# A change to a kernel

A Trainium2 kernel in Tile. Each change is traced through the code before it is run; then its result is given, and at the end why.

## The inputs

From the reference program:

~~~python
kernel_name = 'mk_seq_postln_d1_jaxref_r8_f17f9a'
_drawn_inputs = setup_inputs
def setup_inputs(seed: int=0):
    np.random.seed(seed)
    _w = jnp.asarray
    def _L0_attn_setup():
        import jax, jax.numpy as jnp
        import numpy as np
        H, KV, HD, HID = (32, 8, 128, 512)
        THETA, FACTOR, HI_FF, LO_FF, ORIG_MAX = (500000.0, 8.0, 4.0, 1.0, 1024)
        def _llama3_inv_freq():
            inv = 1.0 / THETA ** (np.arange(0, HD, 2, dtype=np.float64) / HD)
            wavelen = 2.0 * np.pi / inv
            low_wl = ORIG_MAX / LO_FF
            high_wl = ORIG_MAX / HI_FF
            smooth = (ORIG_MAX / wavelen - LO_FF) / (HI_FF - LO_FF)
            scaled = np.where(wavelen > low_wl, inv / FACTOR, inv)
            mid = (wavelen <= low_wl) & (wavelen >= high_wl)
            scaled = np.where(mid, (1 - smooth) * inv / FACTOR + smooth * inv, scaled)
            return scaled.astype(np.float32)
        def _rope_cos_sin(T):
            inv = _llama3_inv_freq()
            pos = np.arange(T, dtype=np.float32)
            freqs = pos[:, None] * inv[None, :]
            emb = np.concatenate([freqs, freqs], axis=-1)
            return (jnp.asarray(np.cos(emb)), jnp.asarray(np.sin(emb)))
        def _rotate_half(x):
            x1, x2 = jnp.split(x, 2, axis=-1)
            return jnp.concatenate([-x2, x1], axis=-1)
        key = jax.random.key(seed)
        ks = jax.random.split(key, 5)
        s = 1.0 / np.sqrt(HID)
        return {'x': jax.random.normal(ks[0], (1, 256, HID), jnp.float32), 'wq': jax.random.normal(ks[1], (HID, H * HD), jnp.float32) * s, 'wk': jax.random.normal(ks[2], (HID, KV * HD), jnp.float32) * s, 'wv': jax.random.normal(ks[3], (HID, KV * HD), jnp.float32) * s, 'wo': jax.random.normal(ks[4], (H * HD, HID), jnp.float32) * s}
    _L0_attn_in = _L0_attn_setup()
    def _L0_ffn_setup():
        import jax, jax.numpy as jnp
        import numpy as np
        RMS_EPS = 1e-05
        key = jax.random.key(seed)
        k1, k2, k3, k4 = jax.random.split(key, 4)
        B, S, H, I = (1, 256, 512, 1792)
        x = jax.random.normal(k1, (B, S, H), dtype=jnp.float32)
        ln_w = jnp.ones((H,), dtype=jnp.float32)
        gate_w = jax.random.normal(k2, (I, H), dtype=jnp.float32) * 0.02
        up_w = jax.random.normal(k3, (I, H), dtype=jnp.float32) * 0.02
        down_w = jax.random.normal(k4, (H, I), dtype=jnp.float32) * 0.02
        return {'x': x, 'ln_w': ln_w, 'gate_w': gate_w, 'up_w': up_w, 'down_w': down_w}
    _L0_ffn_in = _L0_ffn_setup()
    _d = {'L0_attn_x': _L0_attn_in['x'], 'L0_attn_wq': _L0_attn_in['wq'], 'L0_attn_wk': _L0_attn_in['wk'], 'L0_attn_wv': _L0_attn_in['wv'], 'L0_attn_wo': _L0_attn_in['wo'], 'L0_ffn_ln_w': _L0_ffn_in['ln_w'], 'L0_ffn_gate_w': _L0_ffn_in['gate_w'], 'L0_ffn_up_w': _L0_ffn_in['up_w'], 'L0_ffn_down_w': _L0_ffn_in['down_w']}
    _x0 = _d['L0_attn_x']
    _d['L0_attn_x'] = jax.random.normal(jax.random.fold_in(jax.random.key(seed), 1), (1, 1024, 512), dtype=_x0.dtype)
    del _x0
    return _d
def setup_inputs(seed=0):
    import zlib
    import numpy as np
    out = dict(_drawn_inputs(seed))
    spreads = {'L0_ffn_ln_w': (1.0, 0.2)}
    factors = {}
    for name, (base, spread) in spreads.items():
        noise = np.random.default_rng([zlib.crc32(name.encode()), seed]).standard_normal(out[name].shape)
        drawn = base * np.exp(spread * noise) if base else spread * noise
        out[name] = jnp.asarray(drawn.astype(out[name].dtype))
    for name, factor in factors.items():
        out[name] = (out[name] * factor).astype(out[name].dtype)
    return out
~~~

## The kernel

This version passes the check below. Parts that the changes do not touch are left out, as marked.

~~~python
import math
from collections import deque
from contextlib import ExitStack
import concourse.bass as bass
import concourse.tile as tile
from concourse import mybir
from concourse._compat import with_exitstack
from concourse.masks import make_identity
F32 = mybir.dt.float32
BF16 = mybir.dt.bfloat16
AF = mybir.ActivationFunctionType
ALU = mybir.AluOpType
AX = mybir.AxisListType
PSUM = bass.MemoryType.PSUM
P = 128
T = 1024
HID = 512
OH = HID // 2
HEADS = 32
KV = 8
HD = 128
REP = HEADS // KV
INNER = 1792
NT = T // P
NC = HID // P
NI = INNER // P
W = 512
Q = 32
B = P // Q
EPS = 1e-5
MASKED = 3.0e38
ORDER = [7, 1, 5, 3, 4, 2, 6, 0]
REGION = 10
TURNED = 8
ISSUED = 12
LANDED = 3
NORMED = 4
STATISTICS = 1
FACTORS = 3
TURN = 0.5
COPY = 5
PAIR = 7
HEAVY = 33 + 36 + NT // 2 * PAIR
HELD = 1
KEPT = PAIR
PLAIN = [0, 1, KV * REP // 2 - 1]
BY = {0: 12, KV - 1: 3}
MOST = 2.5
STEP = 3.5
LAG = 7
EARLIER = 0
LEAST = 2
# ... lines 53 to 69 left out
):
    nc = tc.nc
    scale = 1.0 / math.sqrt(HD)
    def pool(name, bufs, **kw):
        return ctx.enter_context(tc.tile_pool(name=name, bufs=bufs, **kw))
    const = pool("const", 1)
    small = pool("small", 6)
    wide = pool("wide", 1)
    qp = pool("qp", 1)
    wp = pool("wp", 12)
    cp = pool("cp", 9)
    ps_s = pool("ps_s", 2, space=PSUM)
    ps_m = pool("ps_m", 4, space=PSUM)
    def matmul(*args, **kw):
        tc.keep_in_program_order(nc.tensor.matmul(*args, **kw))
    def turn(dst, src):
        tc.keep_in_program_order(nc.tensor.transpose(dst, src, ident))
    def pair(name):
        return ps_s.tile([P, 2 * W], F32, tag="pair", name=name)
    def mbank(name):
        return ps_m.tile([P, W], F32, tag="mbank", name=name)
    def stat(tag, name):
        return small.tile([P, 1], F32, tag=tag, name=name)
    def rows(name):
        return wp.tile([P, W], F32, tag="w", name=name)
    def piece(name):
        return cp.tile([P, T], F32, tag="c", name=name)
    x_in, sums, res = x, [], [None] * NT
    for k in range(NT // 2):
        t = const.tile([P, 7, OH], F32, tag=f"sums{k}", name=f"sums{k}")
# ... lines 100 to 103 left out
    ident = const.tile([P, P], F32, tag="ident", name="ident")
    make_identity(nc, ident)
    eps = const.tile([P, 2], F32, tag="eps", name="eps")
    nc.gpsimd.memset(eps[:, 0:1], EPS)
    nc.gpsimd.memset(eps[:, 1:2], EPS * EPS)
    lnw = const.tile([P, NC], F32, tag="lnw", name="lnw")
    mvs = const.tile([P, NT, 2], F32, tag="mvs", name="mvs")
    rs = const.tile([P, 2, NT], F32, tag="rs", name="rs")
    def statistics(i, mv, name):
        parts = small.tile([P, 6], F32, tag="bn", name=f"{name}_bn{i}")
        nc.vector.bn_stats(parts, res[i])
        nc.vector.bn_aggr(mv, parts)
    with ExitStack() as att:
        ap = att.enter_context(tc.tile_pool(name="ap", bufs=2))
        xy = att.enter_context(tc.tile_pool(name="xy", bufs=1))
        mask = xy.tile([P, T], BF16, tag="mask", name="mask")
# ... lines 120 to 130 left out
        blocks = wide.tile([P, 7, NC // 2, W], F32, tag="wide", name="blocks")
# ... lines 132 to 134 left out
        xs, ys = (
            xy.tile([P, REGION * B * P], F32, tag=n, name=n) for n in ("turned", "moved")
        )
        wvs, wks, wqs, wos, sums_of = {}, {}, {}, {}, {}
        def load_wv(g):
            if g == KV:
                return
            t = rows(f"wv{g}").rearrange("p (c f) -> p c f", c=NC)
            src = wv[:, g * HD : (g + 1) * HD]
            nc.sync.dma_start(t, src.rearrange("(c p) f -> p c f", p=P))
            wvs[g] = t
        def load_wk(g):
            if g == KV:
                return
            t = ap.tile([P, NC, HD], F32, tag="wk", bufs=1, name=f"wk{g}")
            src = wk[:, g * HD : (g + 1) * HD]
            nc.sync.dma_start(t, src.rearrange("(c p) f -> p c f", p=P))
            nc.gpsimd.tensor_scalar(t, t, -scale, 1.0, ALU.mult, ALU.mult)
            wks[g] = t
        def load_wq(n):
            if n >= HEADS:
                return
            t = rows(f"wq{n}").rearrange("p (c f) -> p c f", c=NC)
            src = wq[:, n * HD : (n + 1) * HD]
            nc.sync.dma_start(t, src.rearrange("(c p) f -> p c f", p=P))
            wqs[n] = t
        def weigh(n):
            if 2 * n >= HEADS or n in PLAIN:
                return
            a, b = wqs[2 * n], wqs[2 * n + 1]
            b11, b21, b12, b22 = a[:, :2], a[:, 2:], b[:, :2], b[:, 2:]
            t = ap.tile([P, 3, NC // 2, HD], F32, tag="uq", bufs=1, name=f"uq{n}")
            u1, u2, u4, u3 = t[:, 0], t[:, 1], t[:, 2], b12
            nc.gpsimd.tensor_tensor(u1, b12, b11, ALU.subtract)
            nc.gpsimd.tensor_tensor(u3, b22, b12, ALU.subtract)
            nc.gpsimd.tensor_tensor(u2, b22, u1, ALU.subtract)
            nc.gpsimd.tensor_tensor(u4, b21, u2, ALU.subtract)
            sums_of[n] = b11, b21, b22, u1, u2, u3, u4
        def difference(w):
            nc.gpsimd.tensor_tensor(w[:, 2:], w[:, 2:], w[:, :2], ALU.subtract)
        def operands(w, even):
            x1, x2 = (s1, a22) if even else (a11, a12)
            return [(w[:, c], (x1 if c < 2 else x2)[:, c % 2]) for c in range(NC)]
        def load_wo(g):
            blocks = {}
            for r in range(2):
                for c in range(2):
                    t = rows(f"wo{g}_{r}{c}").rearrange("p (h f) -> p h f", h=2)
                    h0 = (g * REP + 2 * r) * HD
                    src = wo[h0 : h0 + 2 * HD, c * OH : (c + 1) * OH]
                    nc.sync.dma_start(t, src.rearrange("(h p) f -> p h f", p=P))
                    blocks[r, c] = t
            wos[g] = [blocks[k] for k in ((0, 0), (0, 1), (1, 0), (1, 1))]
            if 0 < g < KV - 1:
                weigh_wo(g)
        def weigh_wo(g):
            b11, b12, b21, b22 = wos[g]
            u1, u2, u4 = (
                rows(f"{n}_{g}").rearrange("p (h f) -> p h f", h=2)
                for n in ("u1", "u2", "u4")
            )
            u3 = b12
            nc.gpsimd.tensor_tensor(u1, b12, b11, ALU.subtract)
            nc.gpsimd.tensor_tensor(u3, b22, b12, ALU.subtract)
            nc.gpsimd.tensor_tensor(u2, b22, u1, ALU.subtract)
            nc.gpsimd.tensor_tensor(u4, b21, u2, ALU.subtract)
            wos[g] = (b11, b21, b22), (u1, u2, u3, u4)
        def load_x(k):
            for n in range(2):
                i = ORDER[2 * k + n]
                to = sums[k][:, 2:4, :] if n else sums[k][:, 1:7:5, :]
                src = x_in[i * P : (i + 1) * P, :]
                nc.sync.dma_start(to, src.rearrange("p (n f) -> p n f", n=2))
        def begin_sums(k):
            a1, _, _, a5, a6, a7, a3 = (sums[k][:, n, :] for n in range(7))
            nc.gpsimd.memset(a1, 0.0)
            nc.gpsimd.memset(sums[k][:, 4:6, :], 0.0)
            nc.gpsimd.tensor_tensor(a3, a3, a5, ALU.subtract)
        def load_block(queue_of, block, half, c):
            queue_of.dma_start(
                block[:, c % 2], x_t[c * P : (c + 1) * P, half * W : (half + 1) * W]
            )
# ... lines 217 to 238 left out
        kTs, vs = {}, {}
        held_q = qp.tile([P, 3, T // 2 // Q, REP, Q], F32, tag="q", name="queries")
        def queries(g, even):
            return held_q[:, (2 * g + even) % 3]
        nc.vector.tensor_tensor(s1, a21, a22, ALU.add)
        current = added = None
        def values(g, even):
            if g not in vs:
                vs[g] = piece(f"v{g}").rearrange("p (j f) -> p j f", j=NT)
            pv = mbank(f"v_ps{g}_{even}")
            for j in range(NT // 2):
                for c, (w, x) in enumerate(operands(wvs[g], even)):
                    matmul(
                        pv[:, j * HD : (j + 1) * HD],
                        lhsT=x[:, j * P : (j + 1) * P],
                        rhs=w,
                        start=(c == 0),
                        stop=(c == NC - 1),
                    )
                if j == NT // 2 - 1:
                    nc.scalar.copy(
                        vs[g][:, 1 - even :: 2, :], pv.rearrange("p (j f) -> p j f", f=HD)
                    )
                    if even:
                        load_wv(g + 1)
                    else:
                        with tc.issue_after(added.ins):
                            difference(wvs[g])
                yield NC * HD / W
        def alike(t, dst):
            return t.rearrange("p (n q) -> p n q", q=dst.shape[-1])
        def rotate(dst, src, even, name):
            nonlocal added
            ts = slice(even * W, (even + 1) * W)
            b = ap.tile([P, W], F32, tag="rope_b", name=f"{name}_b{even}")
            def swapped():
                for to, of in ((slice(0, 64), slice(64, P)), (slice(64, P), slice(0, 64))):
                    nc.vector.tensor_tensor(
                        alike(b, dst)[to], src[of], alike(sin[:, ts], dst)[of], ALU.mult
                    )
            nc.vector.tensor_tensor(dst, src, alike(cos[:, ts], dst), ALU.mult)
            swapped()
            added = nc.gpsimd.tensor_tensor(dst, dst, alike(b, dst), ALU.add)
        chores = deque(), deque()
        def rotate_later(dst, even, name):
            ts = slice(even * W, (even + 1) * W)
            b = []
            def half(to, of):
                if not b:
                    b.append(ap.tile([P, W], F32, tag="rope_b", name=f"{name}_b{even}"))
                nc.vector.tensor_tensor(
                    alike(b[0], dst)[to], dst[of], alike(sin[:, ts], dst)[of], ALU.mult
                )
            def whole():
                nc.vector.tensor_tensor(dst, dst, alike(cos[:, ts], dst), ALU.mult)
                nc.gpsimd.tensor_tensor(dst, dst, alike(b[0], dst), ALU.add)
            low, high = slice(0, 64), slice(64, P)
            chores[even].extend([lambda: half(low, high), lambda: half(high, low), whole])
        def chore(behind=None):
            nonlocal current
            if current is None:
                current = next((c for c in chores if c), None)
            if current is None:
                return False
            with tc.issue_after(behind) if behind is not None else ExitStack():
                current.popleft()()
            if len(current) % 3 == 0:
                current = None
            return True
        def project(dst, w, even, name, diff=True):
            ps = mbank(f"{name}_ps{even}")
            for c, (w_c, x_c) in enumerate(operands(w, even)):
                matmul(ps, lhsT=w_c, rhs=x_c, start=(c == 0), stop=(c == NC - 1))
                if c < NC - 1:
                    yield 1
            rotate(dst, alike(ps, dst), even, name)
            if not even and diff:
                difference(w)
            yield 1
        def project_keys(g, even):
            if g not in kTs:
                kTs[g] = piece(f"kT{g}")
            dst = kTs[g].rearrange("p (n q) -> p n q", q=P)[:, 1 - even :: 2, :]
            yield from project(dst, wks[g], even, f"k{g}")
            if even and g > 0:
                load_wk(g + 1)
        def project_queries(g, head, even):
            dst = queries(g, even)[:, :, head, :]
            yield from project(dst, wqs[g * REP + head], even, f"q{g}_{head}", g > 0)
            if even and head % 2:
                for h in (head - 1, head):
                    load_wq((g + 1) * REP + h)
                weigh((g * REP + head) // 2 + 1)
        def project_two(g, n):
            b11, b21, b22, u1, u2, u3, u4 = sums_of[g * 2 + n]
            u = f"{g}_{n}"
            v = ap.tile([P, W], F32, tag="v", bufs=1, name=f"qv{u}")
            c11, c12, c21, c22 = (
                queries(g, even)[:, :, 2 * n + h, :] for even in range(2) for h in range(2)
            )
            v_q = alike(v, c11)
            ps = {}
            products = (
                (1, b11, a11), (2, b21, a12), (6, u2, s2), (5, u1, s1), (3, b22, s4),
                (7, u3, s3), (4, u4, a22),
            )
            for k, w, x in products:
                ps[k] = mbank(f"q{u}_p{k}")
                q = alike(ps[k], c11)
                for c in range(NC // 2):
                    matmul(
                        ps[k], lhsT=w[:, c], rhs=x[:, c], start=c == 0, stop=c == NC // 2 - 1
                    )
                    if c < NC // 2 - 1:
                        yield 1
                if k == 1:
                    nc.scalar.copy(v, ps[1])
                elif k == 2:
                    nc.vector.tensor_tensor(c11, q, v_q, ALU.add)
                    rotate_later(c11, 0, f"q{u}_0")
                elif k == 6:
                    nc.vector.tensor_tensor(v, ps[6], v, ALU.add)
                elif k == 5:
                    nc.vector.tensor_tensor(c12, q, v_q, ALU.add)
                elif k == 7:
                    nc.vector.tensor_tensor(v, ps[7], v, ALU.add)
                    nc.vector.tensor_tensor(c22, alike(ps[5], c22), v_q, ALU.add)
                    rotate_later(c22, 1, f"q{u}_1")
                elif k == 4:
                    nc.vector.tensor_tensor(c21, q, v_q, ALU.add)
                    rotate_later(c21, 1, f"q{u}_0")
                    for h in range(2):
                        load_wq((g + 1) * REP + 2 * n + h)
                    weigh(g * 2 + n + 1)
                else:
                    nc.vector.tensor_tensor(c12, q, c12, ALU.add)
                    rotate_later(c12, 0, f"q{u}_1")
                yield 1
        def projections(g):
            some = NT // 2 * NC * HD / W
            pieces = [(NC, project_keys(g, even)) for even in range(2)]
            pieces.append((some, values(g, 0)))
            for n in range(REP // 2):
                if g * 2 + n in PLAIN:
                    pieces += [(NC, project_queries(g, 2 * n + h, 0)) for h in range(2)]
                else:
                    pieces.append((PAIR * 2, project_two(g, n)))
            pieces.append((some, values(g, 1)))
            return pieces
        last_of_all = cleared = None
        def scores(g, t, kT, x):
            nonlocal last_of_all, cleared
            n, i, b = (t + 1) * Q, t // B, t % B
            full = (i + 1) * P
            u = f"{g}_{t}"
            s = pair(f"s{u}")
            for k0 in range(0, n, W):
                k1 = min(n, k0 + W)
                matmul(
                    s[:, k0:k1],
                    lhsT=queries(g, i % 2 == 0)[:, i // 2 * B + b].rearrange("p h q -> p (h q)"),
                    rhs=kT[:, k0:k1],
                    start=True,
                    stop=True,
                )
            low = stat("low", f"low{u}")
            extreme = nc.vector.tensor_tensor_reduce(
                out=s[:, :n],
                in0=s[:, :n],
                in1=mask[:, T - n :],
                scale=1.0,
                scalar=MASKED,
                op0=ALU.add,
                op1=ALU.min,
                accum_out=low,
            )
            for _ in range(2 if i == 0 else 1):
                chore(extreme.ins)
            p = piece(f"p{u}")
            if n < full:
                cleared = nc.gpsimd.memset(p[:, n:full], 0.0)
            total = stat("total", f"total{u}")
            nc.scalar.activation(
                p[:, :n], s[:, :n], AF.Exp, bias=low, scale=-1.0, accum_out=total
            )
            share = stat("share", f"share{u}")
            nc.vector.reciprocal(share, total)
            last_of_all = nc.scalar.activation(p[:, :n], p[:, :n], AF.Copy, scale=share)
            if x is None:
                return p[:, :full]
            nc.vector.transpose(
                x[:, :, :, b, :].rearrange("p b j q -> p j b q"),
                p[:, :full].rearrange("p (j b k) -> p j b k", b=B, k=Q),
            )
        def place(g, p, i):
            if g == KV - 1 and p in (0, 4):
                return f"spare{p}", 0, NT
            return ("moved", 0, i + 1) if p % 2 == 0 else ("moved", REGION - i - 1, REGION)
        def overlap(a, b):
            return a[0] == b[0] and a[1] < b[2] and b[1] < a[2]
        def part(region, p, i):
            n = (i + 1) * B * P
            return region[:, :n] if p % 2 == 0 else region[:, REGION * B * P - n :]
        spare = []
        def turned(g, p, i):
            if g == KV - 1 and p == NT - 1:
                return None
            if g == KV - 1 and p in (2, 4):
                x = spare[0][:, NT * B * P :][:, : (i + 1) * B * P]
            else:
                x = part(xs, p, i)
            return x.rearrange("p (b j t q) -> p b j t q", b=B, t=B, q=Q)
        def gather(g, p, i, x):
            if x is None:
                return part(ys, p, i)
            if g == KV - 1 and p == 0:
                spare.append(wide.tile([P, 7 * NC // 2 * W], F32, tag="wide", name="spare"))
# ... lines 456 to 472 left out
        whole = [False] * NT
# ... lines 474 to 476 left out
        def pin(ins):
            if draining:
                tc.keep_in_program_order(ins)
        def statistics(i):
            k = ORDER.index(i)
            parts = small.tile([P, 6], F32, tag="bn", name=f"ln1_bn{i}")
            pin(nc.vector.bn_stats(parts, res[i]))
            pin(nc.vector.bn_aggr(mvs[:, k, :], parts))
        def complete(i):
            whole[i] = True
            due_at[i] = now + STATISTICS
            if draining:
                statistics(i)
            else:
                unknown.append(i)
        def conclude(k):
            a = sums[k]
            a1, a2, a4, a5, a6, a7, a3 = (a[:, n, :] for n in range(7))
            add = nc.gpsimd.tensor_tensor
            add(a6, a1, a6, ALU.add)
            add(a1, a1, a2, ALU.add)
            add(a3, a3, a5, ALU.add)
            add(a2, a6, a3, ALU.add)
            add(a7, a6, a7, ALU.add)
            add(a4, a7, a4, ALU.add)
            add(a5, a7, a5, ALU.add)
# ... lines 503 to 522 left out
        def project_pair(g, k, oT):
            (b11, b21, b22), (u1, u2, u3, u4) = wos[g]
            a11, a12, a21, a22 = (t[:, n * 2 * P :][:, : 2 * P] for t in oT for n in range(2))
            s = ap.tile([P, 3, 2 * P], F32, tag="os", bufs=1, name=f"os{g}_{k}")
# ... lines 527 to 554 left out
        held, both = [], {}
        class Late:
            def __init__(self, g, i, y, at, unturned):
                nonlocal queue
                if unturned:
                    self.at = at + TURNED
                else:
                    queue = max(at + TURNED, queue) + ISSUED
                    self.at = queue + LANDED
                self.weighed = False
                self.place = place(g, ORDER.index(i), i)
                self.left = self.units(g, i)
                self.work = self.pieces(g, i, y, unturned)
            @staticmethod
            def units(g, i):
                p = ORDER.index(i)
                if g == KV - 1:
                    return i + 1 + REP
                return i + 1 + (PAIR if p % 2 and not Late.kept(g, p) else 0)
            @staticmethod
            def kept(g, p):
                return g == KV - 2 and p // 2 >= HELD
            def step(self):
                units = next(self.work, 0)
                self.left -= units
                return units
            def pieces(self, g, i, y, unturned):
# ... lines 582 to 606 left out
                k = p // 2
                first = (g, k) not in both
                if first and keep and k == 2:
                    both[g, k] = [rows(f"held{k}_{n}") for n in range(2)]
                elif first:
                    if keep:
                        t = piece(f"held{k}")
                    else:
                        t = ap.tile([P, 2 * W], F32, tag="oT", name=f"oT{u}")
# ... lines 616 to 629 left out
        class Early:
            def __init__(self, pieces, coming=()):
                self.total = sum(units for units, _ in pieces)
                self.known = self.total
                if coming is held:
                    self.total += (NT // 2 - HELD) * PAIR
                self.coming = coming
                self.work = self.steps(pieces)
                self.done = 0.0
            def steps(self, pieces):
                for _, piece_of in pieces:
                    yield from piece_of
                for _, piece_of in self.coming:
                    yield from piece_of
            def there(self):
                return self.known + sum(units for units, _ in self.coming)
            def step(self):
                assert self.done < self.there()
                units = next(self.work)
                self.done += units
                return units
        now = queue = 0.0
        late, tiles = deque(), []
        def make_room(g, p, i):
            nonlocal now
            for l in tiles:
                while overlap(l.place, place(g, p, i)) and not l.weighed:
                    now += l.step()
        def deal(early, limit, coming, weights, must, cap):
# ... lines 659 to 669 left out
            while now + 0.5 < end:
# ... lines 671 to 679 left out
                now += units
        def run(until, early, pace, must=0, least=0, limit=None):
            nonlocal now
            limit = early.total if limit is None else limit
            filled = 0
            while now < until or filled < least:
# ... lines 686 to 695 left out
                filled += units
            while early.done < must:
                now += early.step()
        keys, even_keys, odd_values, *pieces = [piece_of for _, piece_of in projections(0)]
        for piece_of in [pieces[0], keys, pieces[1], even_keys, *pieces[2:REP], odd_values]:
            for _ in piece_of:
                pass
        with tc.issue_after(added.ins):
            for a in range(REP):
                difference(wqs[a])
            load_wk(1)
            weigh_wo(0)
        for g in range(KV):
            todo, own, odd = [], 0, math.inf
            if g == 0:
                todo.append((NT // 2 * NC * HD / W, values(0, 1)))
            for a in range(REP):
                if (g * REP + a) // 2 in PLAIN:
                    todo.append((NC, project_queries(g, a, 1)))
            needed = sum(units for units, _ in todo)
            if g + 1 < KV:
                odd = sum(units for units, _ in todo) + 3 * NC + 11
                todo += projections(g + 1)
            if g == KV - 1:
                own = sum(units for units, _ in todo)
            early = Early(todo, held if g == KV - 1 else ())
            slots = T // Q
# ... lines 723 to 728 left out
            for p, i in enumerate(ORDER):
                while p % 4 == 0 and (chores[0] or (p and chores[1])):
                    chore()
                if g == KV - 1 and p == 1:
                    load_wo(g)
                if g == 0 and p == 1:
                    for a in ((s3, a11, a21), (s2, s1, a11), (s4, a12, s2)):
                        chores[0].append(lambda a=a: nc.vector.tensor_tensor(*a, ALU.subtract))
                if g == 0 and 0 < p <= NT // 2:
                    with tc.issue_after(cleared.ins):
                        begin_sums(p - 1)
# ... lines 740 to 774 left out
        normed = wide.tile([P, 7, T], F32, tag="wide", name="normed")
        nT = normed[:, :NC]
        def factors(k0, k1):
            var = mvs[:, k0:k1, 1]
            with tc.issue_after(last_of_all.ins):
                nc.scalar.activation(rs[:, 0, k0:k1], var, AF.Sqrt, bias=eps[:, 0:1])
                nc.scalar.activation(
                    rs[:, 1, k0:k1], var, AF.Sqrt, bias=eps[:, 1:2], scale=1.0 + EPS
                )
            pin(nc.vector.reciprocal(rs[:, :, k0:k1], rs[:, :, k0:k1]))
        def norm(k, n):
            tc.keep_in_program_order(
                nc.vector.tensor_scalar(
                    n,
                    res[ORDER[k]],
                    mvs[:, k, 0:1],
                    rs[:, 1, k : k + 1],
                    ALU.subtract,
                    ALU.mult,
                )
            )
# ... lines 796 to 810 left out
        def begin_norm():
# ... lines 812 to 822 left out
            else:
                n = ap.tile([P, W], F32, tag="rope_b", name=f"n{ORDER[begun]}")
# ... lines 825 to 854 left out
    with ExitStack() as ffn:
        gp = ffn.enter_context(tc.tile_pool(name="gp", bufs=2))
        fp = ffn.enter_context(tc.tile_pool(name="fp", bufs=1))
        half = NC // 2
# ... lines 859 to 861 left out
        ns = qp.tile([P, 6, T], F32, tag="q", name="ns")
# ... lines 863 to 882 left out
        def product(out, w, x):
            for c in range(half):
                matmul(
                    out,
                    lhsT=w[:, c, :],
                    rhs=x[:, c, :],
                    start=(c == 0),
                    stop=(c == half - 1),
                )
            return out
        def lower(m, k, w):
            pb = pair(f"pb{k}_{m}")
            p4 = product(pb[:, W:], w[6], a22)
            p5 = product(pb[:, :W], w[3], s1)
            return p5, p4
        def first_lower(wg, wu):
            pbs = [pair(f"pb{k}_0") for k in "gu"]
            def some(pb, w, k0, k1):
                product(pb[:, W + k0 * P : W + k1 * P], w[6], a22[:, :, k0 * P : k1 * P])
            late = ORDER[-2] - NT // 2
# ... lines 903 to 912 left out
            n = gp.tile([P, W], F32, tag="v4", name=f"n{ORDER[-1]}")
# ... lines 914 to 918 left out
        def strassen(m, k, w, p5, p4, c11, c12, c21, c22):
            b11, b21, b22, u1, u2, u3, u4 = w
            u = f"{k}_{m}"
            def bank(name):
                return mbank(f"{name}{u}")
            def kept(tag):
                return gp.tile([P, W], F32, tag=tag, name=f"{tag}{u}")
            p1, p2 = product(bank("p1"), b11, a11), product(bank("p2"), b21, a12)
            p1s, v2, v3, v4 = kept("p1s"), kept("v2"), kept("v3"), kept("v4")
            nc.scalar.copy(p1s, p1)
            nc.vector.tensor_tensor(c11, p2, p1s, ALU.add)
            p6 = product(bank("p6"), u2, s2)
            nc.vector.tensor_tensor(v2, p6, p1s, ALU.add)
            nc.vector.tensor_tensor(v4, p5, v2, ALU.add)
            p7 = product(bank("p7"), u3, s3)
            nc.vector.tensor_tensor(v3, p7, v2, ALU.add)
            nc.vector.tensor_tensor(c22, p5, v3, ALU.add)
            nc.vector.tensor_tensor(c21, v3, p4, ALU.subtract)
            p3 = product(bank("p3"), b22, s4)
            nc.vector.tensor_tensor(c12, p3, v4, ALU.add)
        hT = {}
        places = [normed[:, k] for k in range(NC, 7)] + [ns[:, k] for k in (4, 5)]
        wd, us = [], []
        own = fp.tile([P, 9, OH], F32, tag="us", name="us")
        room = [t[:, n, :] for t in sums for n in (4, 5, 6)] + [own[:, n, :] for n in range(9)]
        def weigh_rows(c):
            (b11, b12), (b21, b22) = ((w[:, :OH], w[:, OH:]) for w in (wd[c], wd[c + NI // 2]))
            u1, u2, u4 = (room.pop() for _ in range(3))
            nc.gpsimd.tensor_tensor(u1, b12, b11, ALU.subtract)
            nc.gpsimd.tensor_tensor(b12, b22, b12, ALU.subtract)
            nc.gpsimd.tensor_tensor(u2, b22, u1, ALU.subtract)
            nc.gpsimd.tensor_tensor(u4, b21, u2, ALU.subtract)
            us.append((b11, b21, b22, u1, u2, b12, u4))
        for m in range(NI // 2):
# ... lines 953 to 960 left out
            for k in (m, m + NI // 2):
# ... lines 962 to 965 left out
                else:
                    hT[k] = fp.tile([P, T], F32, tag=f"h{k}", name=f"hT{k}")
            at = [(m, t0), (m + NI // 2, t0), (m, t1), (m + NI // 2, t1)]
            gs = [
                fp.tile([P, W], F32, tag=f"g{n}", name=f"g{n}_{m}") for n in range(4)
# ... lines 971 to 978 left out
            if m == 1:
                t = piece("wd")
                wd += [rows(f"wd{k}") for k in range(NI - 2)] + [t[:, :W], t[:, W:]]
                with tc.issue_after(loaded.ins):
                    for k in range(NI):
                        c = k // 2 + k % 2 * NI // 2
                        nc.sync.dma_start(wd[c], down_t[c * P : (c + 1) * P, :])
# ... lines 986 to 1001 left out
        NH = NI // 2
        for i in range(NT // 2):
# ... lines 1004 to 1018 left out
            def kept(tag):
                return gp.tile([P, W], F32, tag=tag, name=f"{tag}d{i}")[:, :OH]
            x1, x2 = res[i], res[i + NT // 2]
            x11, x12, x21, x22 = x1[:, :OH], x1[:, OH:], x2[:, :OH], x2[:, OH:]
            p1s, v2, v3, v4 = kept("p1s"), kept("v2"), kept("v3"), kept("v4")
            parts = [small.tile([P, 2, 6], F32, tag=f"bn2{n}", name=f"ln2_bn{i}_{n}") for n in range(2)]
            def into(x, y, engine=nc.vector):
                engine.tensor_tensor(x, y, x, ALU.add)
            def finish(n):
                k, x = i + n * NT // 2, (x1, x2)[n]
                mv = small.tile([P, 2], F32, tag="mv", name=f"ln2_mv{k}")
# ... lines 1030 to 1033 left out
                o = fp.tile([P, W], F32, tag=f"g{i % 2 * 2 + n}", name=f"o{k}")
# ... lines 1035 to 1092 left out
def kernel(**inputs):
# ... lines 1094 to 1115 left out
    args = [
        nc.dram_tensor(k, a.shape, mybir.dt.from_np(a.dtype), kind="ExternalInput").ap()
        for k, a in arrays.items()
    ]
    out = nc.dram_tensor("out", (T, HID), F32, kind="ExternalOutput").ap()
# ... lines 1121 to 1125 left out
~~~

## The check

Each version is built for the chip and then run in the instruction-level simulator with its race detector on. The run must end, and the outputs must be finite and agree with the reference within bounds. A version can fail by a data race, a semaphore race, a deadlock, NaN or inf, wrong values, a read of memory that it has not written, or a refusal by the build. The simulator fills memory that was never written with NaN and refuses most reads of bytes that still belong to an earlier tile. Tile gives a tile its slot at its first write; tiles of one tag take their slots in the order in which the code first writes them, while other ready work may be reordered; a deadlock over slots is found when the kernel is built.

## Change 1, to the kernel above

~~~diff
--- before.py
+++ after.py
@@ -76,8 +76,8 @@
     small = pool("small", 6)
     wide = pool("wide", 1)
     qp = pool("qp", 1)
-    wp = pool("wp", 12)
-    cp = pool("cp", 9)
+    wp = pool("wp", 11)
+    cp = pool("cp", 10)
     ps_s = pool("ps_s", 2, space=PSUM)
     ps_m = pool("ps_m", 4, space=PSUM)
     def matmul(*args, **kw):
@@ -146,32 +146,46 @@
         def load_wk(g):
             if g == KV:
                 return
-            t = ap.tile([P, NC, HD], F32, tag="wk", bufs=1, name=f"wk{g}")
+            t = rows(f"wk{g}").rearrange("p (c f) -> p c f", c=NC)
             src = wk[:, g * HD : (g + 1) * HD]
             nc.sync.dma_start(t, src.rearrange("(c p) f -> p c f", p=P))
             nc.gpsimd.tensor_scalar(t, t, -scale, 1.0, ALU.mult, ALU.mult)
             wks[g] = t
         def load_wq(n):
-            if n >= HEADS:
-                return
             t = rows(f"wq{n}").rearrange("p (c f) -> p c f", c=NC)
             src = wq[:, n * HD : (n + 1) * HD]
             nc.sync.dma_start(t, src.rearrange("(c p) f -> p c f", p=P))
             wqs[n] = t
-        def weigh(n):
-            if 2 * n >= HEADS or n in PLAIN:
+        steps = []
+        for g in range(KV - 2):
+            steps.append(("kv"[g % 2], g + 1, g + 2))
+            steps += [("q", 2 * n, 2 * n + 1) for n in (2 * g + 2, 2 * g + 3)]
+        steps += [("k", KV - 1)] + [("q", n, n + 1) for n in (HEADS - 4, HEADS - 2)]
+        def load(s):
+            if s < len(steps):
+                kind, *which = steps[s]
+                for n in which:
+                    {"q": load_wq, "k": load_wk, "v": load_wv}[kind](n)
+        def weigh(s):
+            if s >= len(steps):
                 return
-            a, b = wqs[2 * n], wqs[2 * n + 1]
+            kind, *which = steps[s]
+            if len(which) < 2 or kind == "q" and which[0] // 2 in PLAIN:
+                return
+            a, b = ({"q": wqs, "k": wks, "v": wvs}[kind][n] for n in which)
             b11, b21, b12, b22 = a[:, :2], a[:, 2:], b[:, :2], b[:, 2:]
-            t = ap.tile([P, 3, NC // 2, HD], F32, tag="uq", bufs=1, name=f"uq{n}")
+            t = ap.tile([P, 3, NC // 2, HD], F32, tag="uq", bufs=1, name=f"uq{s}")
             u1, u2, u4, u3 = t[:, 0], t[:, 1], t[:, 2], b12
             nc.gpsimd.tensor_tensor(u1, b12, b11, ALU.subtract)
             nc.gpsimd.tensor_tensor(u3, b22, b12, ALU.subtract)
             nc.gpsimd.tensor_tensor(u2, b22, u1, ALU.subtract)
             nc.gpsimd.tensor_tensor(u4, b21, u2, ALU.subtract)
-            sums_of[n] = b11, b21, b22, u1, u2, u3, u4
+            sums_of[s] = b11, b21, b22, u1, u2, u3, u4
+        def step_done(s):
+            load(s + 2)
+            weigh(s + 1)
         def difference(w):
-            nc.gpsimd.tensor_tensor(w[:, 2:], w[:, 2:], w[:, :2], ALU.subtract)
+            return nc.gpsimd.tensor_tensor(w[:, 2:], w[:, 2:], w[:, :2], ALU.subtract)
         def operands(w, even):
             x1, x2 = (s1, a22) if even else (a11, a12)
             return [(w[:, c], (x1 if c < 2 else x2)[:, c % 2]) for c in range(NC)]
@@ -242,7 +256,9 @@
             return held_q[:, (2 * g + even) % 3]
         nc.vector.tensor_tensor(s1, a21, a22, ALU.add)
         current = added = None
+        SOME = NT // 2 * NC * HD / W
         def values(g, even):
+            nonlocal added
             if g not in vs:
                 vs[g] = piece(f"v{g}").rearrange("p (j f) -> p j f", j=NT)
             pv = mbank(f"v_ps{g}_{even}")
@@ -259,11 +275,13 @@
                     nc.scalar.copy(
                         vs[g][:, 1 - even :: 2, :], pv.rearrange("p (j f) -> p j f", f=HD)
                     )
-                    if even:
-                        load_wv(g + 1)
+                    if even and g == 0:
+                        load_wv(1)
+                    elif even:
+                        load(1)
                     else:
                         with tc.issue_after(added.ins):
-                            difference(wvs[g])
+                            added = difference(wvs[g])
                 yield NC * HD / W
         def alike(t, dst):
             return t.rearrange("p (n q) -> p n q", q=dst.shape[-1])
@@ -279,8 +297,8 @@
             nc.vector.tensor_tensor(dst, src, alike(cos[:, ts], dst), ALU.mult)
             swapped()
             added = nc.gpsimd.tensor_tensor(dst, dst, alike(b, dst), ALU.add)
-        chores = deque(), deque()
-        def rotate_later(dst, even, name):
+        chores = deque(), deque(), deque()
+        def rotate_later(dst, even, name, when):
             ts = slice(even * W, (even + 1) * W)
             b = []
             def half(to, of):
@@ -293,7 +311,7 @@
                 nc.vector.tensor_tensor(dst, dst, alike(cos[:, ts], dst), ALU.mult)
                 nc.gpsimd.tensor_tensor(dst, dst, alike(b[0], dst), ALU.add)
             low, high = slice(0, 64), slice(64, P)
-            chores[even].extend([lambda: half(low, high), lambda: half(high, low), whole])
+            chores[when].extend([lambda: half(low, high), lambda: half(high, low), whole])
         def chore(behind=None):
             nonlocal current
             if current is None:
@@ -320,71 +338,98 @@
                 kTs[g] = piece(f"kT{g}")
             dst = kTs[g].rearrange("p (n q) -> p n q", q=P)[:, 1 - even :: 2, :]
             yield from project(dst, wks[g], even, f"k{g}")
-            if even and g > 0:
-                load_wk(g + 1)
+            if even and g == KV - 1:
+                step_done(steps.index(("k", g)))
         def project_queries(g, head, even):
             dst = queries(g, even)[:, :, head, :]
             yield from project(dst, wqs[g * REP + head], even, f"q{g}_{head}", g > 0)
-            if even and head % 2:
-                for h in (head - 1, head):
-                    load_wq((g + 1) * REP + h)
-                weigh((g * REP + head) // 2 + 1)
-        def project_two(g, n):
-            b11, b21, b22, u1, u2, u3, u4 = sums_of[g * 2 + n]
-            u = f"{g}_{n}"
-            v = ap.tile([P, W], F32, tag="v", bufs=1, name=f"qv{u}")
-            c11, c12, c21, c22 = (
-                queries(g, even)[:, :, 2 * n + h, :] for even in range(2) for h in range(2)
-            )
-            v_q = alike(v, c11)
+            if g == 0 and even and head == REP - 1:
+                weigh(0)
+        def project_two(s):
+            b11, b21, b22, u1, u2, u3, u4 = sums_of[s]
+            kind, *which = steps[s]
+            u = f"{kind}{which[0]}"
+            v = ap.tile([P, W], F32, tag="v", bufs=1, name=f"sv{u}")
+            def out(n, even):
+                k = which[n]
+                if kind == "q":
+                    return queries(k // REP, even)[:, :, k % REP, :]
+                if k not in (of := {"k": kTs, "v": vs}[kind]):
+                    t = piece(f"{kind}{k}")
+                    of[k] = t if kind == "k" else t.rearrange("p (j f) -> p j f", j=NT)
+                t = of[k].rearrange("p (n q) -> p n q", q=P) if kind == "k" else of[k]
+                return t[:, 1 - even :: 2, :]
+            def done(n, even):
+                if kind == "q":
+                    rotate_later(out(n, even), even, f"{u}_{n}", even)
+                elif kind == "k":
+                    rotate_later(out(n, even), even, f"{u}_{n}", 2 * n)
+            def put(dst, a, b):
+                nc.vector.tensor_tensor(dst, alike(a, dst), b, ALU.add)
             ps = {}
             products = (
                 (1, b11, a11), (2, b21, a12), (6, u2, s2), (5, u1, s1), (3, b22, s4),
                 (7, u3, s3), (4, u4, a22),
             )
             for k, w, x in products:
-                ps[k] = mbank(f"q{u}_p{k}")
-                q = alike(ps[k], c11)
-                for c in range(NC // 2):
-                    matmul(
-                        ps[k], lhsT=w[:, c], rhs=x[:, c], start=c == 0, stop=c == NC // 2 - 1
-                    )
-                    if c < NC // 2 - 1:
-                        yield 1
+                ps[k] = mbank(f"{u}_p{k}")
+                if kind == "v":
+                    for j in range(NT // 2):
+                        for c in range(NC // 2):
+                            matmul(
+                                ps[k][:, j * P : (j + 1) * P],
+                                lhsT=x[:, c, j * P : (j + 1) * P],
+                                rhs=w[:, c],
+                                start=c == 0,
+                                stop=c == NC // 2 - 1,
+                            )
+                        if j == 1:
+                            yield 1
+                else:
+                    for c in range(NC // 2):
+                        matmul(
+                            ps[k], lhsT=w[:, c], rhs=x[:, c], start=c == 0, stop=c == NC // 2 - 1
+                        )
+                        if c < NC // 2 - 1:
+                            yield 1
                 if k == 1:
                     nc.scalar.copy(v, ps[1])
                 elif k == 2:
-                    nc.vector.tensor_tensor(c11, q, v_q, ALU.add)
-                    rotate_later(c11, 0, f"q{u}_0")
+                    put(c := out(0, 0), ps[2], alike(v, c))
+                    done(0, 0)
                 elif k == 6:
                     nc.vector.tensor_tensor(v, ps[6], v, ALU.add)
                 elif k == 5:
-                    nc.vector.tensor_tensor(c12, q, v_q, ALU.add)
+                    put(c := out(1, 0), ps[5], alike(v, c))
+                elif k == 3:
+                    put(c := out(1, 0), ps[3], c)
+                    done(1, 0)
                 elif k == 7:
                     nc.vector.tensor_tensor(v, ps[7], v, ALU.add)
-                    nc.vector.tensor_tensor(c22, alike(ps[5], c22), v_q, ALU.add)
-                    rotate_later(c22, 1, f"q{u}_1")
-                elif k == 4:
-                    nc.vector.tensor_tensor(c21, q, v_q, ALU.add)
-                    rotate_later(c21, 1, f"q{u}_0")
-                    for h in range(2):
-                        load_wq((g + 1) * REP + 2 * n + h)
-                    weigh(g * 2 + n + 1)
+                    put(c := out(1, 1), ps[5], alike(v, c))
+                    done(1, 1)
                 else:
-                    nc.vector.tensor_tensor(c12, q, c12, ALU.add)
-                    rotate_later(c12, 0, f"q{u}_1")
+                    put(c := out(0, 1), ps[4], alike(v, c))
+                    done(0, 1)
+                    step_done(s)
                 yield 1
         def projections(g):
-            some = NT // 2 * NC * HD / W
-            pieces = [(NC, project_keys(g, even)) for even in range(2)]
-            pieces.append((some, values(g, 0)))
-            for n in range(REP // 2):
-                if g * 2 + n in PLAIN:
-                    pieces += [(NC, project_queries(g, 2 * n + h, 0)) for h in range(2)]
+            s, pieces = 3 * (g - 1), []
+            if g == 1:
+                pieces += [(SOME, values(1, even)) for even in range(2)]
+            if g < KV - 1:
+                pieces.append((PAIR * 2, project_two(s)))
+            else:
+                pieces += [(NC, project_keys(g, even)) for even in range(2)]
+            for n in (2 * g, 2 * g + 1):
+                s += 1
+                if n in PLAIN:
+                    pieces += [(NC, project_queries(g, 2 * (n % 2) + h, 0)) for h in range(2)]
                 else:
-                    pieces.append((PAIR * 2, project_two(g, n)))
-            pieces.append((some, values(g, 1)))
+                    pieces.append((PAIR * 2, project_two(s)))
             return pieces
+        def first_queries(g):
+            return {1: 3, KV - 1: 2}.get(g, 1)
         last_of_all = cleared = None
         def scores(g, t, kT, x):
             nonlocal last_of_all, cleared
@@ -606,9 +651,7 @@
                         yield 1
                 k = p // 2
                 first = (g, k) not in both
-                if first and keep and k == 2:
-                    both[g, k] = [rows(f"held{k}_{n}") for n in range(2)]
-                elif first:
+                if first:
                     if keep:
                         t = piece(f"held{k}")
                     else:
@@ -696,26 +739,34 @@
                 filled += units
             while early.done < must:
                 now += early.step()
-        keys, even_keys, odd_values, *pieces = [piece_of for _, piece_of in projections(0)]
-        for piece_of in [pieces[0], keys, pieces[1], even_keys, *pieces[2:REP], odd_values]:
+        for piece_of in (
+            project_queries(0, 0, 0),
+            project_keys(0, 0),
+            project_queries(0, 1, 0),
+            project_keys(0, 1),
+            project_queries(0, 2, 0),
+            project_queries(0, 3, 0),
+            values(0, 0),
+        ):
             for _ in piece_of:
                 pass
         with tc.issue_after(added.ins):
             for a in range(REP):
                 difference(wqs[a])
-            load_wk(1)
-            weigh_wo(0)
+            load(0)
         for g in range(KV):
             todo, own, odd = [], 0, math.inf
             if g == 0:
-                todo.append((NT // 2 * NC * HD / W, values(0, 1)))
+                todo.append((SOME, values(0, 1)))
             for a in range(REP):
                 if (g * REP + a) // 2 in PLAIN:
                     todo.append((NC, project_queries(g, a, 1)))
             needed = sum(units for units, _ in todo)
             if g + 1 < KV:
-                odd = sum(units for units, _ in todo) + 3 * NC + 11
-                todo += projections(g + 1)
+                pieces = projections(g + 1)
+                todo += pieces
+                odd = sum(units for units, _ in todo) + 11
+                odd -= sum(units for units, _ in pieces[first_queries(g + 1) :])
             if g == KV - 1:
                 own = sum(units for units, _ in todo)
             early = Early(todo, held if g == KV - 1 else ())
@@ -727,7 +778,7 @@
             passed = 0.0
             due = now
             for p, i in enumerate(ORDER):
-                while p % 4 == 0 and (chores[0] or (p and chores[1])):
+                while p % 4 == 0 and (chores[0] or p and chores[1] or g % 2 == 0 and chores[2]):
                     chore()
                 if g == KV - 1 and p == 1:
                     load_wo(g)
@@ -736,6 +787,8 @@
                         chores[0].append(lambda a=a: nc.vector.tensor_tensor(*a, ALU.subtract))
                 if g == 0 and 0 < p <= NT // 2:
                     with tc.issue_after(cleared.ins):
+                        if p == 2:
+                            weigh_wo(0)
                         begin_sums(p - 1)
                 x = turned(g, p, i)
                 unturned = []
@@ -924,16 +977,16 @@
             def kept(tag):
                 return gp.tile([P, W], F32, tag=tag, name=f"{tag}{u}")
             p1, p2 = product(bank("p1"), b11, a11), product(bank("p2"), b21, a12)
-            p1s, v2, v3, v4 = kept("p1s"), kept("v2"), kept("v3"), kept("v4")
-            nc.scalar.copy(p1s, p1)
-            nc.vector.tensor_tensor(c11, p2, p1s, ALU.add)
+            v, v4 = kept("v"), kept("v4")
+            nc.scalar.copy(v, p1)
+            nc.vector.tensor_tensor(c11, p2, v, ALU.add)
             p6 = product(bank("p6"), u2, s2)
-            nc.vector.tensor_tensor(v2, p6, p1s, ALU.add)
-            nc.vector.tensor_tensor(v4, p5, v2, ALU.add)
+            nc.vector.tensor_tensor(v, p6, v, ALU.add)
+            nc.vector.tensor_tensor(v4, p5, v, ALU.add)
             p7 = product(bank("p7"), u3, s3)
-            nc.vector.tensor_tensor(v3, p7, v2, ALU.add)
-            nc.vector.tensor_tensor(c22, p5, v3, ALU.add)
-            nc.vector.tensor_tensor(c21, v3, p4, ALU.subtract)
+            nc.vector.tensor_tensor(v, p7, v, ALU.add)
+            nc.vector.tensor_tensor(c22, p5, v, ALU.add)
+            nc.vector.tensor_tensor(c21, v, p4, ALU.subtract)
             p3 = product(bank("p3"), b22, s4)
             nc.vector.tensor_tensor(c12, p3, v4, ALU.add)
         hT = {}
@@ -1017,10 +1070,12 @@
             for c in range(NH):
                 nc.vector.tensor_tensor(s4[c], a12[c], s2[c], ALU.subtract)
             def kept(tag):
-                return gp.tile([P, W], F32, tag=tag, name=f"{tag}d{i}")[:, :OH]
+                bufs = 1 if tag == "v2" else None
+                return gp.tile([P, W], F32, tag=tag, bufs=bufs, name=f"{tag}d{i}")[:, :OH]
             x1, x2 = res[i], res[i + NT // 2]
             x11, x12, x21, x22 = x1[:, :OH], x1[:, OH:], x2[:, :OH], x2[:, OH:]
-            p1s, v2, v3, v4 = kept("p1s"), kept("v2"), kept("v3"), kept("v4")
+            p1s, v2, v4 = kept("v"), kept("v2"), kept("v4")
+            v3 = v2
             parts = [small.tile([P, 2, 6], F32, tag=f"bn2{n}", name=f"ln2_bn{i}_{n}") for n in range(2)]
             def into(x, y, engine=nc.vector):
                 engine.tensor_tensor(x, y, x, ALU.add)
~~~

### Trace

1. Hunks in order.
 - Pools: `wp` goes from 12 to 11 slots of [P, W] F32 (2048 bytes each), `cp` from 9 to 10 slots of [P, T] F32 (4096 bytes each).
 - `load_wk` moves from `ap` tag "wk" to `rows`, tag "w". `load_wq` loses its guard. New `steps`, `load`, `weigh(s)` and `step_done`.
 - `values`: `added` becomes nonlocal, and the load after the even half changes.
 - `chores` has three queues; `rotate_later` takes `when`.
 - `project_keys`, `project_queries`, `project_two` and `projections` are rewritten around steps; `project_two` now serves k, v and q through `mbank` and tag "v".
 - `Late.pieces`: the held pair of rows becomes a piece (tag "c").
 - `odd`, the chore drain and the place of `weigh_wo(0)` change.
 - `strassen`: p1s, v2, v3 collapse into one "v". The down part uses "v", a single-buffered "v2" shared with v3, and "v4".

2. Space. In attention: -2048 (`wp`) + 4096 (`cp`) - 2048 ("wk" gone) = 0 bytes. In the feed-forward part: `wp` and `cp` together add 2048. `gp` went from p1s, v2, v3, v4 at two slots each (16384 bytes) to v and v4 at two plus v2 at one (10240), so it loses 6144. The net change is negative and no new space refusal follows.

3. The step table. For g=0: ("k",1,2), ("q",4,5), ("q",6,7). For g=1: ("v",2,3), ("q",8,9), ("q",10,11). For g=5: ("v",6,7), ("q",24,25), ("q",26,27). The tail is ("k",7), ("q",28,29), ("q",30,31), giving 21 steps. `s = 3 * (g - 1)` gives 0 at g=1, 15 at g=6 and 18 at g=7, which match. Values 1 is handled by `values(1, even)`, and keys 7 by `project_keys`. Every group gets its k and v.

4. Does any step read `sums_of` or weights before they exist? `load(0)` in the prologue fills wks[1] and wks[2]. `weigh(0)` follows `project_queries(0, 3, 1)`, which comes in `todo` before `project_two(0)`. `values(1, 1)` calls `load(1)`, also before `project_two(0)` in `projections(1)`. At the end of step 0, `step_done(0)` loads step 2 and weighs step 1. In the middle, step 9 loads 11 and weighs 10. At step 18 `project_keys(7, 1)` calls `step_done(18)`, which loads step 20 and weighs step 19. At 19 `load(21)` is stopped by `s < len(steps)`, and `weigh(20)` returns because 30 // 2 = 15 is in `PLAIN`. The names are all present.

5. Operand forms in `project_two`. For v the output is [P, 4, 128] from `vs[k][:, 1 - even :: 2, :]`, and `alike(v, c)` splits 512 into 4 by 128, so shapes agree. Each v product puts four 128-column groups into one PSUM bank, each with its own start. A group closes with c=1 before the next opens, so clearing the bank's bits does not harm a finished group; the Trainium skill's PSUM page says that bits, not data, are cleared. These pieces are VectorE additions with one PSUM input, which is legal.

6. The recurrences. With `v = p1`, c11 = p2 + v; then v = p6 + v; c12 takes p5 + v; v = p7 + v; c22 = p5 + v; c21 = p4 + v. That is the former arithmetic in the former order. In `strassen`, v4 = p5 + v is formed before v is overwritten by p7, so sharing the buffer keeps the values. The down part's `v3 = v2` depends on lines left out; nothing is claimed about their order.

7. Slots of tag "w" in the attention. A full wo group in Strassen form takes 4 blocks plus u1, u2, u4 = 7; current and next steps take 2 + 2 = 4; together 11. The count fits the new `bufs`, though the exact moments of `load_wo` lie partly in unseen lines.

8. Who else takes tag "w"? The removed `held` rows are gone. The feed-forward part still has, outside every hunk, `wd += [rows(f"wd{k}") for k in range(NI - 2)] + [t[:, :W], t[:, W:]]`. `NI = INNER // P` = 1792 / 128 = 14, so 12 tiles are asked of `rows`. `rows` is `wp.tile([P, W], F32, tag="w", name=name)` with no `bufs` of its own, and `wp` is now `pool("wp", 11)`. Are all 12 alive at once?

9. First writes are the loads: `c = k // 2 + k % 2 * NI // 2`. By precedence `k % 2 * NI // 2` is 0 or 7, so c runs 0, 7, 1, 8, 2, 9, 3, 10, 4, 11, 5, 12, 6, 13. Members 12 and 13 lie in the piece. The rows first written are 0, 7, 1, 8, 2, 9, 3, 10, 4, 11, 5 (eleven), then 6 as the twelfth. Even if every earlier holder of "w" has been released, wd6 finds all 11 slots held by other wd tiles and needs one of those eleven to be released.

10. Can one of them be released before wd6 is read? `weigh_rows(c)` takes views of `wd[c]` and `wd[c + NI // 2]`, and `us.append((b11, b21, b22, u1, u2, b12, u4))` keeps b11, b12, b21, b22 in those same tiles; only u1, u2, u4 go to `room`. The down loop is `for i in range(NT // 2)`, with `res[i]` and `res[i + NT // 2]` as outputs. The sum over the 1792 inner rows needs every c for every i, so wd0 to wd5 and wd7 to wd11 are read again at i=3. The inner matmul lines are left out, but the contraction itself fixes that each i uses all seven c.

11. The cycle. wd6 is written only after some other wd tile is released; that release waits for its reader at i=3. `matmul` passes every matmul through `tc.keep_in_program_order`, so i=3 comes after i=0, and i=0 needs c=6, hence wd6. With 12 slots the same list fitted exactly; with 11 it cannot. No reordering helps, since the i=0 products need all 12 rows while i=3 still has to read them. The cycle is independent of timing.

12. Remaining places. Chore queue 2 holds the rotation of the second key group, drained when `g % 2 == 0` at p=0 and p=4, before that group's scores at the next odd g. `weigh_wo(0)` moves to p=2 at g=0, behind `cleared`; its first reader lies in project_pair, partly left out. Of the two, the first would not be met ahead of a build-time slot cycle.

13. Weighing. Steps, arithmetic and space close. The twelve simultaneous wd rows in eleven slots do not, and the fault is certain on any schedule. A deadlock over slots is found when the kernel is built, so no race or wrong value has a chance to appear first. The forecast is a deadlock at the load of wd6.

Verdict before the run: it deadlocks (chance of passing: 4 in 100).

### Result

The version deadlocked.

~~~text
DeadlockException: Deadlock detected!
Tile wd6_7525 (needed by I-7543, InstDMACopy from kernel.py::1038) is waiting for a slot of tag 'w' of pool 'wp' (bufs=11); all of that tag's slots are held by wd0_7519, wd10_7529, wd11_7530, wd1_7520, wd2_7521, wd3_7522, wd4_7523, wd5_7524, wd7_7526, wd8_7527, wd9_7528.
If the tiles on a line above must be live at the same time, raise bufs= for their tag or give some of them another tag.
  line 1176, in kernel: with tile.TileContext(nc) as tc:
~~~

## Trying a fix

Steps 8 to 11 found this fault: `wd6` lacks a slot because `wp` has `bufs=11` and `rows` is asked for `NI - 2` = 12 tiles. The repair keeps 11 and puts two members into the slot that `cp` gained, 9 to 10.

~~~diff
--- before.py
+++ after.py
@@ -1031,6 +1031,8 @@
                 nc.gpsimd.tensor_tensor(h, h, g, ALU.mult)
             if m == 1:
-                t = piece("wd")
-                wd += [rows(f"wd{k}") for k in range(NI - 2)] + [t[:, :W], t[:, W:]]
+                wd += [rows(f"wd{k}") for k in range(NI - 4)]
+                for n in range(2):
+                    t = piece(f"wd_pair{n}")
+                    wd += [t[:, :W], t[:, W:]]
                 with tc.issue_after(loaded.ins):
                     for k in range(NI):
~~~

Ten rows fit 11 slots, and two pieces carry members 10 to 13, so all 14 stay live. The second lasting piece takes the slot added to `cp`; 8 remain for other pieces, as before. No pool grows, so space is unchanged. The main risk is a fault that the build stop hid: `v3 = v2` in the down part rests on left-out lines, and the new chore queue and buffers have not yet been run. Chance of passing: 82 in 100.

The patched version passed the check.

The run confirms that ten rows and two pieces fit, and that no fault hidden behind the build stop fails the check; it was not a run on a chip. The patch cures the fault: all 14 members keep storage of their own, and the patch writes in no ordering call. Its price is a second `cp` slot held by the down weights. `v3 = v2` passed only together with the rest, so it is not proven alone. No other printed place needs the same mend.

## Why change 1 failed

Tiles that must live together need as many slots as there are tiles, counted per tag in each phase that uses the pool. The rule is the one that the build's message states. Before the change, `pool("wp", 12)` gave the unchanged `range(NI - 2)` list exactly the slots it asked for. The release order behind it is inferred from the contraction, because the down matmuls are left out.

On a chip. The build stops while the instructions are being ordered, so no program exists and nothing reaches a chip.

The trace in hindsight. Steps 8 to 11 decided it, and the message bears them out.

Step 12 is false in "before that group's scores at the next odd g". For keys, `done` hands `rotate_later` the queue `2 * n`, so queue 2 takes the second group of steps ("k",1,2), ("k",3,4) and ("k",5,6): groups 2, 4 and 6. Their scores come at even g, which is where `g % 2 == 0` drains the queue.

Step 7's total of 11 was partly a guess, as the moments of `load_wo` are unseen. The patched version keeps `pool("wp", 11)` in the attention and passes, which shows that 11 slots are enough there. It keeps the steps, chores and shared "v" too.

To carry over. When a change lowers `bufs` of a shared pool or adds tiles to one of its tags, count for each tag the tiles that must be live together, including those in later phases that the diff does not touch, and compare the largest count with the slots of that tag.
